# A change to a kernel

A Trainium2 kernel in raw Bass. Each change is traced through the code before it is run; then its result is given, and at the end why.

## The inputs

The reference program's inputs, by name, type and shape:

~~~text
L0_attn_x: float32 [4, 1024, 256]
L0_attn_W_kvd: float32 [256, 64]
L0_attn_b_kvd: float32 [64]
L0_attn_W_ku: float32 [64, 2048]
L0_attn_b_ku: float32 [2048]
L0_attn_W_vu: float32 [64, 2048]
L0_attn_b_vu: float32 [2048]
L0_attn_W_kr: float32 [64, 1024]
L0_attn_b_kr: float32 [1024]
L0_attn_W_qd: float32 [256, 192]
L0_attn_b_qd: float32 [192]
L0_attn_W_qu: float32 [192, 2048]
L0_attn_b_qu: float32 [2048]
L0_attn_W_qr: float32 [192, 1024]
L0_attn_b_qr: float32 [1024]
L0_attn_W_o: float32 [2048, 256]
L0_attn_b_o: float32 [256]
L0_ffn_weight: float32 [256, 256]
L0_ffn_bias: float32 [256]
~~~

## The kernel

This version passes the check below. Parts that the changes do not touch are left out, as marked.

~~~python
from contextlib import ExitStack
import numpy as np
import concourse.bass as bass
from concourse import mybir
F32 = mybir.dt.float32
F32R = mybir.dt.float32r
BF16 = mybir.dt.bfloat16
ACT = mybir.ActivationFunctionType
ALU = mybir.AluOpType
AX = mybir.AxisListType
ds = bass.ds
P = 128
NB, SEQ, HID = 4, 1024, 256
NH, HD, RD = 16, 128, 64
KVC, QC = 64, 192
NT = SEQ // P
HALF = SEQ // 2
PAIRS = NH // 2
SCALE = float(np.float32(1.0 / np.sqrt(HD + RD)))
EPS = 1e-5
MASKED = 1.0e30
LONG_SHORT = tuple((NT - 1 - n, n) for n in range(NT // 2))
BLOCKS = len(LONG_SHORT)
SCORE_ITEMS = 4
DRAIN = 3
GROUPS = 5
KEY_CHUNKS = {qt: [(c, max(256, min(HALF, (qt + 1) * P - c))) for c in range(0, (qt + 1) * P, HALF)] for qt in range(NT)}
KEY_CHUNKS[4] = [(0, 384), (384, 256)]
KEY_COLUMN = {qt: P if qt == 4 else 0 for qt in range(NT)}
assert all((long + 2) // 2 + (short + 2) // 2 == GROUPS for long, short in LONG_SHORT)
ROPE_K, QUERY_X, QUERY_Y = range(3)
PROJ_ITEMS = 3
ROPE_OPS, HI_OPS = 10, 4
LN_PIECES = 4
LN_TILES = NT // LN_PIECES
COMBINE_STEPS, REFINE_STEPS = 4, 5
PROLOGUE = (("transpose", 0, 0), ("transpose", 0, 1), ("down", 0, 0), ("down", 0, 1), ("project", 0, ROPE_K), ("project", 0, QUERY_X),
            ("project", 0, QUERY_Y), ("bias", 0, 0), ("linear", 0, 0), ("linear", 0, 1), ("natural", 0, 0), ("natural", 0, 1))
STEPS = NB * PAIRS
NEXT_PAIR = {(0, 0): (ROPE_K,), (0, 3): (QUERY_X,), (1, 1): (QUERY_Y,)}
NEXT_BATCH = {(5, 3, 0): (("transpose", 0),), (5, 3, 3): (("transpose", 1),), (6, 0, 3): (("down", 0),), (6, 1, 2): (("down", 1),),
              (6, 2, 2): (("linear", 0),), (6, 3, 2): (("linear", 1),), (7, 3, 0): (("natural", 0),), (7, 3, 2): (("natural", 1),)}
def ring_entries():
    entries = list(PROLOGUE)
    for g in range(STEPS * BLOCKS):
        m, n = divmod(g, BLOCKS)
        b, pair = divmod(m, PAIRS)
        for x in range(SCORE_ITEMS):
            if b + 1 < NB:
                entries += [(what, b + 1, k) for what, k in NEXT_BATCH.get((pair, n, x), ())]
            if m + 1 < STEPS:
                entries += [("project", m + 1, k) for k in NEXT_PAIR.get((n, x), ())]
            entries.append(("score", g, x))
    return entries
ENTRIES = ring_entries()
ITEM = {entry: i for i, entry in enumerate(ENTRIES)}
def is_block(g):
    return 0 <= g < STEPS * BLOCKS
WQ = 2 * 2 * P
WK = P
WP_COLS = 2 * WQ + 2 * WK
WV_COLS = 2 * 2 * HID
B_QU, B_KU, B_VU, B_KR, B_QR, B_DOWN = 0, NH, 2 * NH, 3 * NH, 3 * NH + PAIRS, 3 * NH + 2 * PAIRS
COLUMNS = B_DOWN + 2
LOAD_HEADS = 4
NORM_STEPS = 10
def wq_part(parts, part):
    return parts[:, part * WQ:(part + 1) * WQ].rearrange("p (a b c) -> p a b c", a=2, b=2)
def wk_part(parts, part):
    return parts[:, 2 * WQ + part * WK:][:, 0:WK]
def build(nc, x, W_kvd, b_kvd, W_ku, b_ku, W_vu, b_vu, W_kr, b_kr, W_qd, b_qd, W_qu, b_qu, W_qr, b_qr,
          W_o, b_o, W_ffn, b_ffn, cos_t, sin_t, out):
    wp_dram = nc.dram_tensor("wp_scratch", (PAIRS, P, WP_COLS), F32R).ap()
    wv_dram = nc.dram_tensor("wv_scratch", (PAIRS, P, WV_COLS), F32R).ap()
    with ExitStack() as ctx:
        def sb(name, shape, dt=F32):
            return ctx.enter_context(nc.sbuf_tensor(name, shape, dt))
        def sem(name):
            return ctx.enter_context(nc.semaphore(name))
# ... lines 80 to 107 left out
        with ExitStack() as early:
            def sb_early(name, shape, dt=F32):
                return early.enter_context(nc.sbuf_tensor(name, shape, dt))
# ... lines 111 to 121 left out
        probs_hi, probs_lo = sb("probs_hi", [P, 4, 512], F32R), sb("probs_lo", [P, 4, 512], F32R)
        u_hi = [sb(f"u_hi{w}", [P, 2 * P], F32R) for w in range(2)]
        u_pair = [sb(f"u_pair{w}", [P, 2 * P], F32R) for w in range(2)]
        acc = sb("acc", [P, NT, HID])
        q_hi.append([sb(f"q_hi1{h}", [P, SEQ], F32R) for h in range(2)])
# ... lines 127 to 129 left out
        ring = [ctx.enter_context(nc.psum_tensor(f"ring{i}", [P, SEQ], F32)) for i in range(2)]
        turn = [ctx.enter_context(nc.psum_tensor(f"turn{i}", [P, 512], F32)) for i in range(2)]
        u_ps = ctx.enter_context(nc.psum_tensor("u_ps", [P, 512], F32))
        o_ps = ctx.enter_context(nc.psum_tensor("o_ps", [P, 2, HID], F32))
# ... lines 134 to 156 left out
        evacuated = sem("evacuated")
        swap_done, rope_step, hi_step, k_lo_ready = sem("swap_done"), sem("rope_step"), sem("hi_step"), sem("k_lo_ready")
        min_ready = sem("min_ready")
        exp_ready = sem("exp_ready")
        turn_full, turned_hi, turned_ready = sem("turn_full"), sem("turned_hi"), sem("turned_ready")
        u_full, u_hi_ready, u_ready, u_copied = sem("u_full"), sem("u_hi_ready"), sem("u_ready"), sem("u_copied")
        o_full, inv_ready, acc_half, acc_ready = sem("o_full"), sem("inv_ready"), sem("acc_half"), sem("acc_ready")
        block = ctx.enter_context(nc.Block())
        SPREAD_DMAS = 4
        SWAP_DMAS = 4
        ROWS_DMAS, TURN_DMAS, ROPE_W_DMAS = 10, 4, 5
        LOADS = NH // LOAD_HEADS
        fold_ps = (u_ps[:, :], o_ps[:, :, :].rearrange("p a b -> p (a b)"))
        QA, QB, VU, KU = (slice(i * P, (i + 1) * P) for i in range(4))
        KU_BKU = slice(3 * P + 64, 4 * P + 1)
        def parts_of(p):
            return (wp, wv[0]) if p == 0 else (wp_parts[(p - 1) % 2], wv_parts[(p - 1) % 2])
        def wait_stored(engine, p):
            engine.wait_ge(parts_stored[0 if p == 0 else 1 + (p - 1) % 2], 32 * (1 if p == 0 else (p - 1) // 2 + 1))
        def slot_of(entry):
            return ITEM[entry] % 2
        def half_tiles(k):
            return slice(k * NT // 2, (k + 1) * NT // 2)
        def natural_columns(slot):
            return ring[slot][:, 0:NT // 2 * P].rearrange("p (t c) -> p t c", c=P)
        def groups_of(g):
            return [(w, qt, kt, min(2, qt + 1 - kt)) for w, qt in enumerate(LONG_SHORT[g % BLOCKS])
                    for kt in range(0, qt + 1, 2)]
        def probs_of(g, w, h):
            long, short = LONG_SHORT[g % BLOCKS]
            return probs[g % 2][h][:, (long + 1) * P * w:][:, 0:((long, short)[w] + 1) * P]
        def rope(engine, m, steps):
            slot = m % 2
            x_rows, y_rows, rows = slice(64, P), slice(0, 64), slice(0, P)
            for n in steps:
                if not (m == 0 and n == 0):
                    engine.wait_ge(rope_step, m * ROPE_OPS + n)
                if n == 0:
                    if m == 0:
                        engine.wait_ge(trig_loaded, 32)
                    engine.wait_ge(swap_done, m * (32 * SWAP_DMAS) + 16 * SWAP_DMAS)
                if n == 3:
                    engine.wait_ge(swap_done, m * (32 * SWAP_DMAS) + 32 * SWAP_DMAS)
                if m > 0 and n in (3, 9):
                    engine.wait_ge(k_lo_ready, m * 2 + (1 if n == 3 else 2))
                if n >= 8:
                    engine.wait_ge(hi_step, m * HI_OPS + n - 5)
                to, a, b, op = (
                    (k_rope[rows, :], k_rope[rows, :], cos[rows, :], ALU.mult),
                    (swapped[rows, :], swapped[rows, :], sin[rows, :], ALU.mult),
                    (k_rope[rows, :], k_rope[rows, :], swapped[rows, :], ALU.add),
                    (q_x[x_rows, :], q_x[x_rows, :], cos[x_rows, :], ALU.mult),
                    (q_y[y_rows, :], q_y[y_rows, :], cos[y_rows, :], ALU.mult),
                    (swapped[rows, :], swapped[rows, :], sin[rows, :], ALU.mult),
                    (q_x[x_rows, :], q_x[x_rows, :], swapped[x_rows, :], ALU.add),
                    (q_y[y_rows, :], q_y[y_rows, :], swapped[y_rows, :], ALU.add),
                    (q_lo[slot][0][rows, :], q_x[rows, :], q_hi[slot][0][:, :].bitcast(F32), ALU.subtract),
                    (q_lo[slot][1][rows, :], q_y[rows, :], q_hi[slot][1][:, :].bitcast(F32), ALU.subtract),
                )[n]
                engine.tensor_tensor(to, a, b, op).then_inc(rope_step, 1)
        def low_keys(engine, m, h):
            rows = (slice(64, P), slice(0, 64))[h]
            if m == 1 and h == 1:
                wait_stored(engine, PAIRS - 2)
                wait_stored(engine, PAIRS - 1)
            engine.wait_ge(rope_step, m * ROPE_OPS + (3 if m == 0 else 9 - 6 * h))
            engine.wait_ge(hi_step, m * HI_OPS + 2 - h)
            engine.tensor_tensor(k_lo[m % 2][h][rows, :], k_rope[rows, :], k_hi[m % 2][h][rows, :].bitcast(F32),
                                 ALU.subtract).then_inc(k_lo_ready, 1)
        @block.sync
        def _(sp):
            def swap(m, which):
                if which == 0:
                    sp.wait_ge(evacuated, m * PROJ_ITEMS + ROPE_K + 1)
                    if m > 0:
                        sp.wait_ge(rope_step, (m - 1) * ROPE_OPS + 8)
                else:
                    sp.wait_ge(evacuated, m * PROJ_ITEMS + PROJ_ITEMS)
                    sp.wait_ge(rope_step, m * ROPE_OPS + 3)
                for rows, source in ((0, k_rope if which == 0 else q_y), (64, k_rope if which == 0 else q_x)):
                    for a, b in ((rows, rows + 32), (rows + 32, rows)):
                        sp.dma_start(swapped[a:a + 32, :], source[b:b + 32, :]).then_inc(swap_done, 16)
            def load_wp(m):
                sp.wait_ge(ring_full, ITEM["project", m - 1, QUERY_Y] + 1)
                if m == 1:
                    wait_stored(sp, 0)
                if m < PAIRS:
                    wait_stored(sp, m)
                sp.dma_start(wp[:, :].bitcast(F32), wp_dram[ds(m % PAIRS, 1)].rearrange("a p c -> p (a c)").bitcast(F32)).then_inc(wp_loaded, 16)
            def load_wv(m):
                if m > 1:
                    sp.wait_ge(acc_ready, (m - 1) * BLOCKS * 2)
                if m < PAIRS:
                    wait_stored(sp, m)
                sp.dma_start(wv[m % 2][:, :, :, :].rearrange("p a b c -> p (a b c)").bitcast(F32),
                             wv_dram[ds(m % PAIRS, 1)].rearrange("a p c -> p (a c)").bitcast(F32)).then_inc(wv_loaded, 16)
            def load_x(b):
                sp.wait_ge(acc_ready, ((b - 1) * PAIRS + 1) * BLOCKS * 2)
                sp.dma_start(x_sb[:, :, :], x[ds(b, 1)].rearrange("a (t p) d -> p (a t) d", p=P)).then_inc(x_loaded, 16)
            def stack(b):
                sp.wait_ge(down_lo, b * 2 + 2)
                for rows, part in ((slice(0, 64), qb_kv_hi), (slice(64, P), qb_kv_lo)):
                    sp.dma_start(kv_stack[rows, :].bitcast(F32), part[64:P, :].bitcast(F32)).then_inc(stacked, 16)
                    sp.dma_start(qb_stack[rows, :].bitcast(F32), part[0:64, :].bitcast(F32)).then_inc(stacked, 16)
            def spread_keys(slot, blocks_done=None):
                if blocks_done is not None:
                    sp.wait_ge(min_ready, blocks_done * SCORE_ITEMS)
                for keys, part in ((k_hi[slot], qb_kv_hi), (k_lo[slot], qb_kv_lo)):
                    sp.dma_start(keys[0][0:64, :].bitcast(F32), part[64:P, :].bitcast(F32)).then_inc(keys_spread[slot], 16)
                    sp.dma_start(keys[1][64:P, :].bitcast(F32), part[64:P, :].bitcast(F32)).then_inc(keys_spread[slot], 16)
            def store(b, n):
                sp.wait_ge(acc_ready, (((b + 1) * PAIRS - 1) * BLOCKS + n + 1) * 2)
                for qt in LONG_SHORT[n]:
                    sp.dma_start(out[b, qt * P:(qt + 1) * P, :], acc[:, qt, :]).then_inc(stored[n], 16)
            def step(m):
                b, pair = divmod(m, PAIRS)
                if m + 1 < STEPS:
                    if pair == PAIRS - 1:
                        stack(b + 1)
                    swap(m + 1, 0)
                    if pair == PAIRS - 1:
                        spread_keys(0, m * BLOCKS)
                    if pair == 0:
                        if b == 0:
                            wait_stored(sp, PAIRS - 2)
                            wait_stored(sp, PAIRS - 1)
                        spread_keys(1, m * BLOCKS if b > 0 else None)
                    swap(m + 1, 1)
                if pair == 0 and b > 0:
                    store(b - 1, 2)
                    store(b - 1, 3)
                if m + 2 < STEPS:
                    load_wp(m + 2)
                if m + 1 < STEPS:
                    load_wv(m + 1)
                if pair == 1 and b + 1 < NB:
                    load_x(b + 1)
                if pair == PAIRS - 1:
                    store(b, 0)
                    store(b, 1)
            def load_heads(turn):
                if turn >= 2:
                    sp.wait_ge(head_turned, (turn - 1) * LOAD_HEADS)
                heads = slice(turn * LOAD_HEADS * HD, (turn + 1) * LOAD_HEADS * HD)
                for to, source in ((qu_a, W_qu[0:P, heads]), (qu_b, W_qu[P:QC, heads]), (ku, W_ku[:, heads]), (vu, W_vu[:, heads])):
                    sp.dma_start(to[turn % 2][:, :], source).then_inc(turn_loaded[turn % 2], 16)
            def load_row(to, source):
                sp.dma_start(to, source).then_inc(rows_loaded, 16)
# ... lines 305 to 324 left out
            stack(0)
            swap(0, 0)
            spread_keys(0)
            swap(0, 1)
            load_wp(1)
            for m in range(STEPS):
                step(m)
            store(NB - 1, 2)
            store(NB - 1, 3)
            for n in range(BLOCKS):
                sp.wait_ge(stored[n], 32 * NB)
        @block.gpsimd
        def _(pool):
            def residual(b):
                if b > 0:
                    pool.wait_ge(xn_ready, b * LN_PIECES)
                else:
                    pool.wait_ge(xn0_ready, 2)
                    pool.wait_ge(bias_left, 1)
                for t in range(NT):
                    pool.tensor_tensor(x_sb[:, t, :], x_sb[:, t, :], bias_out[:, :], ALU.add).then_inc(residual_ready, 1)
            def combine(b):
                mean, diff, squares = (moments[:, i, :] for i in range(3))
                done = (b - 1) * COMBINE_STEPS
                pool.wait_ge(stats_ready, b * LN_PIECES)
                pool.tensor_tensor(mean, stats[:, :, 1], stats[:, :, 4], ALU.add)
                pool.tensor_tensor(diff, stats[:, :, 1], stats[:, :, 4], ALU.subtract)
                pool.tensor_tensor(squares, stats[:, :, 2], stats[:, :, 5], ALU.add).then_inc(combine_step, 1)
                pool.wait_ge(combine_step, done + 1)
                pool.tensor_scalar(mean, mean, -0.5, None, ALU.mult)
                pool.tensor_scalar(diff, diff, 0.5, None, ALU.mult)
                pool.tensor_scalar(squares, squares, 1.0 / HID, EPS, ALU.mult, ALU.add).then_inc(combine_step, 1)
                pool.wait_ge(combine_step, done + 2)
                pool.tensor_tensor(diff, diff, diff, ALU.mult).then_inc(combine_step, 1)
                pool.wait_ge(combine_step, done + 3)
                pool.tensor_tensor(var_eps[:, :], diff, squares, ALU.add).then_inc(combine_step, 1)
                pool.wait_ge(combine_step, done + 4)
            def refine(b):
                done = (b - 1) * REFINE_STEPS
                pool.wait_ge(inverse_ready, b)
                pool.tensor_tensor(newton[:, :], rstd[:, :], rstd[:, :], ALU.mult).then_inc(refine_step, 1)
                pool.wait_ge(refine_step, done + 1)
                pool.tensor_tensor(newton[:, :], newton[:, :], var_eps[:, :], ALU.mult).then_inc(refine_step, 1)
                pool.wait_ge(refine_step, done + 2)
                pool.tensor_scalar(newton[:, :], newton[:, :], -0.5, 1.5, ALU.mult, ALU.add).then_inc(refine_step, 1)
                pool.wait_ge(refine_step, done + 3)
                pool.tensor_tensor(rstd[:, :], rstd[:, :], newton[:, :], ALU.mult).then_inc(refine_step, 1)
                pool.wait_ge(refine_step, done + 4)
                pool.tensor_tensor(shift[:, :], moments[:, 0, :], rstd[:, :], ALU.mult).then_inc(refine_step, 1)
                pool.wait_ge(refine_step, done + 5)
            def down_low(b, k):
                pool.wait_ge(down_hi, b * 2 + k + 1)
                pool.tensor_tensor((qa_lo, qb_kv_lo)[k][:, :], (down_a, down_b)[k], (qa_hi, qb_kv_hi)[k][:, :].bitcast(F32),
                                   ALU.subtract).then_inc(down_lo, 1)
                pool.wait_ge(down_lo, b * 2 + k + 1)
            def step(m):
                b, pair = divmod(m, PAIRS)
                more = b + 1 < NB
                if m + 1 == STEPS:
                    return
                rope(pool, m + 1, range(0, 3))
                low_keys(pool, m + 1, 1)
                if more and pair in (3, 4):
                    pool.wait_ge(k_lo_ready, (m + 1) * 2 + 1)
                    (combine, refine)[pair - 3](b + 1)
                rope(pool, m + 1, range(3, 8))
                if more and pair == 6:
                    pool.wait_ge(rope_step, (m + 1) * ROPE_OPS + 8)
                    down_low(b + 1, 0)
                    down_low(b + 1, 1)
                rope(pool, m + 1, range(8, 9))
                low_keys(pool, m + 1, 0)
                rope(pool, m + 1, range(9, 10))
                if more and pair == 5:
                    pool.wait_ge(rope_step, (m + 1) * ROPE_OPS + ROPE_OPS)
                    residual(b + 1)
                    pool.wait_ge(residual_ready, (b + 2) * NT)
            def rope_columns(p):
                if p >= 3:
                    wait_stored(pool, p - 2)
                to = parts_of(p)[0]
                done = p * 2
                for part in range(2):
                    for h in range(2):
                        other = slice(64 - 64 * h, P - 64 * h)
                        head = slice((p * 2 + h) * RD, (p * 2 + h + 1) * RD)
                        q_to, k_to = wq_part(to, part)[:, h, :, other], wk_part(to, part)[:, other]
                        if part == 0:
                            pool.tensor_copy(q_to, qr[:, :, head])
                            last = pool.tensor_copy(k_to, kr[:, head])
                        else:
                            pool.tensor_tensor(q_to, qr[:, :, head], wq_part(to, 0)[:, h, :, other].bitcast(F32), ALU.subtract)
                            last = pool.tensor_tensor(k_to, kr[:, head], wk_part(to, 0)[:, other].bitcast(F32), ALU.subtract)
                    last.then_inc(rope_w_ready, 1)
                    pool.wait_ge(rope_w_ready, done + part + 1)
            def store_parts(p):
                pool.wait_ge(fold_lo, p * 2 + 2)
                parts, values = parts_of(p)
                stored_p = parts_stored[0 if p == 0 else 1 + (p - 1) % 2]
                pool.dma_start(wp_dram[p].bitcast(F32), parts[:, :].bitcast(F32)).then_inc(stored_p, 16)
                pool.dma_start(wv_dram[p].bitcast(F32), values[:, :, :, :].rearrange("p a b c -> p (a b c)").bitcast(F32)).then_inc(stored_p, 16)
            pool.memset(ident[:, :], 0.0).then_inc(ident_made, 1)
            pool.wait_ge(ident_made, 1)
            pool.affine_select(out=ident[:, :], in_=ident[:, :], compare_op=ALU.not_equal, fill=1.0, base=0,
                               pattern=[[-1, P]], channel_multiplier=1).then_inc(ident_made, 1)
            def load_rope_w(to, source):
                pool.dma_start(to, source).then_inc(rope_w_loaded, 16)
            load_rope_w(qr[:, 0, :], W_qr[0:P, :])
            for rows in (slice(0, 64), slice(64, P)):
                load_rope_w(qr[rows, 1, :], W_qr[P:QC, :])
                load_rope_w(kr[rows, :], W_kr)
            pool.dma_start(ffn[:, :, :], W_ffn.rearrange("(c p) n -> p c n", p=P)).then_inc(ffn_loaded, 16)
            for i, bias in enumerate((b_o, b_ffn)):
                pool.dma_start(b_rows[:, i, :], bias.partition_broadcast(P)).then_inc(b_rows_loaded, 16)
            pool.dma_start(cos[:, :], cos_t).then_inc(trig_loaded, 16)
            pool.dma_start(sin[:, :], sin_t).then_inc(trig_loaded, 16)
            pool.memset(mask_bf[:, :], 0.0).then_inc(ident_made, 1)
            pool.memset(ones[:, :], 1.0).then_inc(ident_made, 1)
            pool.memset(nat_wc[:, :], 0.0).then_inc(ident_made, 1)
            pool.wait_ge(ident_made, 5)
            pool.affine_select(out=mask_bf[:, :], in_=mask_bf[:, :], compare_op=ALU.is_ge, fill=MASKED, base=0,
# ... lines 446 to 450 left out
            for rows in range(2):
                last = pool.tensor_scalar(qr[:, rows, :], qr[:, rows, :], -SCALE, None, ALU.mult)
            last.then_inc(rope_scaled, 1)
            pool.wait_ge(rope_scaled, 1)
# ... lines 455 to 465 left out
            store_parts(PAIRS - 1)
            for m in range(STEPS):
                step(m)
        @block.scalar
        def _(act):
            def leave(what, b, k):
                entry = (what, b, k)
                act.wait_ge(ring_full, ITEM[entry] + 1)
                full = ring[slot_of(entry)][:, :]
                if what == "transpose":
                    act.activation(xn_t[:, k, :], full, ACT.Identity).then_inc(xnt_ready, 1)
                elif what == "down":
                    act.activation((down_a, down_b)[k], full, ACT.Identity, bias=b_down[:, k:k + 1]).then_inc(down_ready, 1)
                elif what == "natural":
                    act.wait_ge(c_ready, b * 2 + k + 1)
                    act.activation(nat_full[:, half_tiles(k), :], natural_columns(slot_of(entry))[:, :, 0:KVC], ACT.Identity).then_inc(nat_left, 1)
            def project_left(m, k):
                entry = ("project", m, k)
                act.wait_ge(ring_full, ITEM[entry] + 1)
                if k == ROPE_K and m > 0:
                    act.wait_ge(k_lo_ready, m * 2)
                if m == 0:
                    act.wait_ge(fold_lo, 2)
                act.activation((k_rope, q_x, q_y)[k][:, :], ring[slot_of(entry)][:, :], ACT.Identity,
                               bias=bias_p[:, ds(m % PAIRS, 1), k]).then_inc(evacuated, 1)
            def evacuate(g, k):
                if g // BLOCKS + 1 < STEPS:
                    project_left(g // BLOCKS + 1, k)
            def next_inverse(b):
                if b < NB:
                    act.wait_ge(combine_step, b * COMBINE_STEPS)
                    act.activation(log[:, :], var_eps[:, :], ACT.Ln).then_inc(log_ready, 1)
                    act.wait_ge(log_ready, b)
                    act.activation(rstd[:, :], log[:, :], ACT.Exp, scale=-0.5).then_inc(inverse_ready, 1)
            def next_apply(b, piece):
                if b < NB:
                    act.wait_ge(refine_step, b * REFINE_STEPS)
                    for t in range(piece * LN_TILES, (piece + 1) * LN_TILES):
                        last = act.activation(xn[:, t, :], x_sb[:, t, :], ACT.Identity, scale=rstd[:, t:t + 1], bias=shift[:, t:t + 1])
                    last.then_inc(xn_ready, 1)
            def next_left(what, b, k):
                if b < NB:
                    leave(what, b, k)
            def down_high(b, k):
                act.wait_ge(down_ready, b * 2 + k + 1)
                act.activation((qa_hi, qb_kv_hi)[k][:, :], (down_a, down_b)[k], ACT.Identity).then_inc(down_hi, 1)
            def next_down_high(b, k):
                if b < NB:
                    act.wait_ge(ring_full, ITEM["project", b * PAIRS - 1, QUERY_Y] + 1)
                    down_high(b, k)
            def natural_high(b):
                act.wait_ge(nat_left, b * 2 + 2)
                act.activation(kv_nat[:, :, 0:KVC], nat_full, ACT.Identity).then_inc(nat_hi, 1)
            def high_keys_of(m):
                if m == 1:
                    wait_stored(act, PAIRS - 2)
                    wait_stored(act, PAIRS - 1)
                act.wait_ge(rope_step, m * ROPE_OPS + 3)
                for h, rows in ((1, slice(0, 64)), (0, slice(64, P))):
                    act.activation(k_hi[m % 2][h][rows, :], k_rope[rows, :], ACT.Identity).then_inc(hi_step, 1)
            def high_queries_of(m, h):
                act.wait_ge(rope_step, m * ROPE_OPS + 7 + h)
                act.activation(q_hi[m % 2][h][:, :], (q_x, q_y)[h][:, :], ACT.Identity).then_inc(hi_step, 1)
            def high_keys(g):
                if g // BLOCKS + 1 < STEPS:
                    high_keys_of(g // BLOCKS + 1)
            def high_queries(g, h):
                if g // BLOCKS + 1 < STEPS:
                    high_queries_of(g // BLOCKS + 1, h)
            def exponent(g, x):
                if not is_block(g):
                    return
                h, w = divmod(x, 2)
                act.wait_ge(min_ready, g * SCORE_ITEMS + x + 1)
                p = probs_of(g, w, h)
                r = (g * SCORE_ITEMS + x) % 8
                act.activation(p, p, ACT.Exp, scale=-1.0, bias=row_min[:, r:r + 1],
                               accum_out=row_sum[:, g % 4, w, h:h + 1]).then_inc(exp_ready, 1)
            def turned_high(g, i):
                if not is_block(g):
                    return
                width, r = groups_of(g)[i][3] * 2 * P, g * GROUPS + i
                act.wait_ge(turn_full, r + 1)
                act.activation(probs_hi[:, r % 4, 0:width], turn[r % 2][:, 0:width], ACT.Identity).then_inc(turned_hi, 1)
            def u_high(g, w):
                if is_block(g):
                    act.wait_ge(u_full, g * 2 + w + 1)
                    act.activation(u_hi[w][:, :], u_ps[:, 0:2 * P], ACT.Identity).then_inc(u_hi_ready, 1)
                if w == 1 and (g + 1) % (PAIRS * BLOCKS) == 0 and g + 1 < STEPS * BLOCKS:
                    natural_high((g + 1) // (PAIRS * BLOCKS))
            def u_again(g, w):
                if not is_block(g):
                    return
                act.wait_ge(u_hi_ready, g * 2 + w + 1)
                act.activation(u_pair[w][64:P, :], u_hi[w][0:64, :].bitcast(F32), ACT.Identity).then_inc(u_copied, 1)
            def sequence(g):
                b, pair, n = g // (PAIRS * BLOCKS), g // BLOCKS % PAIRS, g % BLOCKS
                if n == 0:
                    evacuate(g, ROPE_K)
                    turned_high(g - 1, 0)
                    u_again(g - 2, 0)
                    u_high(g - 2, 1)
                    turned_high(g - 1, 1)
                    if pair == 4:
                        next_inverse(b + 1)
                    turned_high(g - 1, 2)
                    if pair == 5:
                        next_apply(b + 1, 1)
                    turned_high(g - 1, 3)
                    exponent(g, 0)
                    exponent(g, 1)
                    u_high(g - 1, 0)
                    u_again(g - 2, 1)
                    exponent(g, 2)
                    turned_high(g - 1, 4)
                    u_again(g - 1, 0)
                    if pair == 6:
                        next_left("down", b + 1, 0)
                    evacuate(g, QUERY_X)
                    turned_high(g, 0)
                    turned_high(g, 1)
                    exponent(g, 3)
                    high_keys(g)
                    if pair == 5:
                        next_apply(b + 1, 2)
                    evacuate(g, QUERY_Y)
                    u_high(g - 1, 1)
                    turned_high(g, 2)
                elif n == 1:
                    exponent(g, 0)
                    u_again(g - 2, 1)
                    if pair == 6:
                        next_down_high(b + 1, 0)
                        next_left("down", b + 1, 1)
                    turned_high(g - 1, 3)
                    exponent(g, 1)
                    exponent(g, 2)
                    turned_high(g - 1, 4)
                    u_high(g - 1, 0)
                    turned_high(g, 0)
                    if pair == 5:
                        next_apply(b + 1, 3)
                    u_again(g - 1, 0)
                    if pair == 4:
                        next_apply(b + 1, 0)
                    exponent(g, 3)
                    u_high(g - 1, 1)
                    turned_high(g, 1)
                    turned_high(g, 2)
                elif n == 2:
                    exponent(g, 0)
                    turned_high(g - 1, 3)
                    if pair == 6:
                        next_down_high(b + 1, 1)
                    u_again(g - 2, 1)
                    exponent(g, 1)
                    exponent(g, 2)
                    turned_high(g - 1, 4)
                    if pair == 5:
                        next_left("transpose", b + 1, 0)
                    if pair == 7:
                        next_left("natural", b + 1, 0)
                    u_high(g - 1, 0)
                    exponent(g, 3)
                    turned_high(g, 0)
                    u_again(g - 1, 0)
                    high_queries(g, 0)
                    u_high(g - 1, 1)
                    turned_high(g, 1)
                else:
                    exponent(g, 0)
                    turned_high(g - 1, 2)
                    high_queries(g, 1)
                    if pair == 7:
                        next_left("natural", b + 1, 1)
                    exponent(g, 1)
                    turned_high(g - 1, 3)
                    if pair == 5:
                        next_left("transpose", b + 1, 1)
                    u_again(g - 2, 1)
                    turned_high(g - 1, 4)
                    exponent(g, 2)
                    u_high(g - 1, 0)
                    exponent(g, 3)
            def head_turned_high(i):
                act.wait_ge(head_turned, i + 1)
                if i >= 2:
                    act.wait_ge(fold_full, i - 1)
                act.activation(turned[i % 2][:, 4 * P:4 * P + 1], cols[:, B_KU + i:B_KU + i + 1], ACT.Identity)
                act.activation(turned[i % 2][:, 0:4 * P], turn[i % 2][:, :], ACT.Identity).then_inc(turned_w_ready, 1)
            def folded_high(i):
                p, h = divmod(i, 2)
                act.wait_ge(fold_full, i + 1)
                if p >= 3 and h == 0:
                    wait_stored(act, p - 2)
                f, (parts, values) = fold_ps[i % 2], parts_of(p)
                folded = f[:, 0:130].rearrange("p (b c) -> p b c", b=2)[:, :, 0:64]
                act.activation(wq_part(parts, 0)[:, h, :, 64 * h:64 * h + 64], folded, ACT.Identity, scale=-SCALE)
                act.activation(values[:, h, 0, :], f[:, 256:512], ACT.Identity)
                act.activation(values[0:64, h, 1, :], f[0:64, 256:512], ACT.Identity).then_inc(fold_hi, 1)
            def first_inverse():
                act.wait_ge(norm_step, 5)
                act.activation(log[:, :], var_eps[:, :], ACT.Ln).then_inc(norm_log, 1)
                act.wait_ge(norm_log, 1)
                act.activation(rstd[:, :], log[:, :], ACT.Exp, scale=-0.5).then_inc(norm_inverse, 1)
            def first_apply():
                act.wait_ge(norm_step, NORM_STEPS)
                for t in range(NT // 2, NT):
                    last = act.activation(xn[:, t, :], x_sb[:, t, :], ACT.Identity, scale=rstd[:, t:t + 1], bias=shift[:, t:t + 1])
                last.then_inc(xn0_ready, 1)
            act.preload_act_table_set("natural_log_exp_and_others")
            for c in range(2):
                act.dma_start(wo[:, c * LOAD_HEADS:(c + 1) * LOAD_HEADS, :],
                              W_o[c * LOAD_HEADS * P:(c + 1) * LOAD_HEADS * P, :].rearrange("(h p) n -> p h n", p=P)).then_inc(wo_loaded[c], 16)
            act.wait_ge(cols_ready, 1)
            head_turned_high(0)
            head_turned_high(1)
            first_inverse()
            for i in range(NH):
                folded_high(i)
                if i + 2 < NH:
                    head_turned_high(i + 2)
                if i == 0:
                    first_apply()
                elif i == 1:
                    leave("transpose", 0, 0)
                    leave("transpose", 0, 1)
                elif i == 2:
                    for k in range(2):
                        leave("down", 0, k)
                        down_high(0, k)
                elif i == 5:
                    for k in (ROPE_K, QUERY_X, QUERY_Y):
                        project_left(0, k)
                elif i == 7:
# ... lines 701 to 705 left out
            leave("natural", 0, 1)
            for g in range(STEPS * BLOCKS + DRAIN):
                sequence(g)
        @block.vector
        def _(dve):
            def leave(what, b, k):
                entry = (what, b, k)
                if what == "natural":
                    dve.wait_ge(ring_full, ITEM[entry] + 1)
                    dve.tensor_tensor(c_t[b % 2][:, half_tiles(k), :], natural_columns(slot_of(entry))[:, :, KVC:KVC + NH],
                                      c0[:, :].unsqueeze(1).to_broadcast([P, NT // 2, NH]), ALU.add).then_inc(c_ready, 1)
                elif what == "linear":
                    dve.wait_ge(residual_ready, b * NT + NT)
                    dve.wait_ge(ring_full, ITEM[entry] + 1)
                    some = half_tiles(k)
                    dve.tensor_tensor(x_sb[:, some, :], ring[slot_of(entry)][:, :].rearrange("p (t n) -> p t n", n=HID), x_sb[:, some, :],
                                      ALU.add).then_inc(linear_ready, 1)
            def next_left(what, b, k):
                if b < NB:
                    leave(what, b, k)
            def first_down_low(k):
                dve.wait_ge(down_hi, k + 1)
                dve.tensor_tensor((qa_lo, qb_kv_lo)[k][:, :], (down_a, down_b)[k], (qa_hi, qb_kv_hi)[k][:, :].bitcast(F32),
                                  ALU.subtract).then_inc(down_lo, 1)
            def next_statistics(b, piece):
                if b < NB:
                    if piece == 0:
                        dve.wait_ge(x_loaded, b * 16)
                    for t in range(piece * LN_TILES, (piece + 1) * LN_TILES):
                        last = dve.bn_stats(stats[:, t, :], x_sb[:, t, :])
                    last.then_inc(stats_ready, 1)
            def natural_low(b):
                dve.wait_ge(nat_hi, b + 1)
                dve.tensor_tensor(kv_nat[:, :, KVC:2 * KVC], nat_full, kv_nat[:, :, 0:KVC].bitcast(F32), ALU.subtract).then_inc(nat_ready, 1)
            def minimum(g, x):
                if not is_block(g):
                    return
                h, w = divmod(x, 2)
# ... lines 744 to 752 left out
            def turned_low(g, i):
                if not is_block(g):
                    return
                width, r = groups_of(g)[i][3] * 2 * P, g * GROUPS + i
                dve.wait_ge(turned_hi, r + 1)
                dve.tensor_tensor(probs_lo[:, r % 4, 0:width], turn[r % 2][:, 0:width],
                                  probs_hi[:, r % 4, 0:width].bitcast(F32), ALU.subtract).then_inc(turned_ready, 1)
            def u_low(g, w):
                if is_block(g):
                    dve.wait_ge(u_hi_ready, g * 2 + w + 1)
                    dve.tensor_tensor(u_pair[w][0:64, :], u_ps[0:64, 0:2 * P], u_hi[w][0:64, :].bitcast(F32), ALU.subtract).then_inc(u_ready, 1)
                if w == 1 and (g + 1) % (PAIRS * BLOCKS) == 0 and g + 1 < STEPS * BLOCKS:
                    natural_low((g + 1) // (PAIRS * BLOCKS))
            def invert_sums(g):
                if not is_block(g):
                    return
                dve.wait_ge(exp_ready, (g + 1) * SCORE_ITEMS)
                dve.reciprocal(row_inv[:, g % 4, :, :], row_sum[:, g % 4, :, :]).then_inc(inv_ready, 1)
            def accumulate(g, w, h):
                if not is_block(g):
                    return
                b, pair, n = g // (PAIRS * BLOCKS), g // BLOCKS % PAIRS, g % BLOCKS
                qt, done = LONG_SHORT[n][w], g * 2 + w + 1
                inv, start = row_inv[:, g % 4, w, h:h + 1], acc
                if h == 0:
# ... lines 778 to 783 left out
                    dve.wait_ge(inv_ready, g + 1)
                    dve.wait_ge(o_full, done)
                else:
                    dve.wait_ge(acc_half, done)
# ... lines 788 to 875 left out
            def bias_columns():
                dve.wait_ge(cols_full, 1)
                dve.tensor_copy(cols[:, :], turn[0][:, 0:COLUMNS]).then_inc(cols_ready, 1)
                dve.wait_ge(cols_ready, 1)
                dve.tensor_copy(bias_p[:, :, ROPE_K], cols[:, B_KR:B_KR + PAIRS])
                for rows, k in ((slice(64, P), QUERY_X), (slice(0, 64), QUERY_Y)):
                    dve.tensor_scalar(bias_p[rows, :, k], cols[rows, B_QR:B_QR + PAIRS], -SCALE, None, ALU.mult)
                dve.tensor_tensor(bprod[:, :], cols[:, B_QU:B_QU + NH], cols[:, B_KU:B_KU + NH], ALU.mult).then_inc(bias_step, 1)
            def first_moments():
# ... lines 885 to 893 left out
                dve.wait_ge(norm_step, 2)
                dve.tensor_scalar(mean, mean, -0.5, None, ALU.mult)
                dve.tensor_scalar(diff, diff, 0.5, None, ALU.mult)
                dve.tensor_scalar(squares, squares, 1.0 / HID, EPS, ALU.mult, ALU.add).then_inc(norm_step, 1)
                dve.wait_ge(norm_step, 3)
# ... lines 899 to 916 left out
            def folded_low(i):
                p, h = divmod(i, 2)
                to = slice(64 * h, 64 * h + 64)
                f, (parts, values) = fold_ps[i % 2], parts_of(p)
                chunks = f[:, 0:130].rearrange("p (b c) -> p b c", b=2)
                dve.wait_ge(fold_hi, i + 1)
                dve.scalar_tensor_tensor(out=wq_part(parts, 1)[:, h, :, to], in0=chunks[:, :, 0:64], scalar=-SCALE,
                                         in1=wq_part(parts, 0)[:, h, :, to].bitcast(F32), op0=ALU.mult, op1=ALU.subtract)
                dve.tensor_tensor(values[64:P, h, 1, :], f[64:P, 256:512], values[64:P, h, 0, :].bitcast(F32), ALU.subtract)
                dve.tensor_scalar(bias_p[to, p:p + 1, QUERY_X + h], f[to, 130:131], -SCALE, None, ALU.mult)
                dve.tensor_scalar(wc_a[:, i:i + 1], chunks[:, 0, 64:65], SCALE, None, ALU.mult)
                dve.tensor_scalar(nat_wc[0:64, KVC + i:KVC + i + 1], chunks[0:64, 1, 64:65], SCALE, None, ALU.mult).then_inc(fold_lo, 1)
            def binary_ffn():
                dve.wait_ge(ffn_loaded, 16)
                dve.tensor_reduce(alpha[:, :], ffn[:, :, :], AX.X, ALU.add, apply_absolute_value=True).then_inc(ffn_step, 1)
                dve.tensor_scalar(ffn_bin[:, :, :], ffn[:, :, :], 0.0, 2.0, ALU.is_ge, ALU.mult).then_inc(ffn_step, 1)
                dve.wait_ge(ffn_step, 2)
                dve.tensor_scalar(alpha[:, :], alpha[:, :], 1.0 / HID, None, ALU.mult).then_inc(ffn_step, 1)
                dve.wait_ge(ffn_step, 3)
                for o in range(2):
# ... lines 937 to 942 left out
            def value_bias(load):
                dve.wait_ge(wo_loaded[load], 16)
                for h in range(load * LOAD_HEADS, (load + 1) * LOAD_HEADS):
                    bias = cols[:, B_VU + h:B_VU + h + 1]
                    if h == 0:
                        dve.tensor_scalar(bias_acc[:, :], wo[:, h, :], bias, None, ALU.mult).then_inc(bias_step, 1)
                    else:
                        dve.wait_ge(bias_step, h + 1)
                        dve.scalar_tensor_tensor(out=bias_acc[:, :], in0=wo[:, h, :], scalar=bias, in1=bias_acc[:, :], op0=ALU.mult,
                                                 op1=ALU.add).then_inc(bias_step, 1)
            def output_bias():
                dve.wait_ge(b_rows_loaded, 32)
                dve.tensor_tensor(bias_out[:, :], b_rows[:, 0, :], b_rows[:, 1, :], ALU.add).then_inc(bias_step, 1)
            def bias_leave():
                entry = ("bias", 0, 0)
                full = ring[slot_of(entry)]
                dve.wait_ge(bias_step, NH + 2)
                dve.wait_ge(ring_full, ITEM[entry] + 1)
                dve.tensor_tensor(bias_out[:, :], full[:, 0:HID], bias_out[:, :], ALU.add)
                dve.tensor_scalar(c0[:, :], full[:, HID:HID + NH], SCALE, None, ALU.mult)
                dve.tensor_copy(ffn_t[:, :, :].rearrange("p a c -> p (a c)"), full[:, HALF:SEQ]).then_inc(bias_left, 1)
            bias_columns()
# ... lines 965 to 967 left out
            for i in range(NH):
# ... lines 969 to 978 left out
                elif i == 5:
                    rope(dve, 0, range(0, 3))
                elif i == 6:
                    value_bias(3)
# ... lines 983 to 986 left out
                elif i == 8:
                    rope(dve, 0, range(3, 8))
                elif i == 9:
                    bias_leave()
                elif i == 11:
                    rope(dve, 0, range(8, ROPE_OPS))
                elif i >= 14:
                    leave("linear", 0, i - 14)
            dve.wait_ge(bias_left, 1)
            leave("natural", 0, 0)
            leave("natural", 0, 1)
            for g in range(STEPS * BLOCKS + DRAIN):
                sequence(g)
        @block.tensor
        def _(pe):
# ... lines 1002 to 1019 left out
            def begin(what, b, k):
                if b == NB:
                    return
                entry = (what, b, k)
# ... lines 1024 to 1085 left out
            def project(g, k):
                if g // BLOCKS + 1 < STEPS:
                    project_pair(g // BLOCKS + 1, k)
            def mask(g, x):
                if not is_block(g):
                    return
                qt, entry = LONG_SHORT[g % BLOCKS][x % 2], ("score", g, x)
                slot_left(entry)
                pe.matmul(ring[slot_of(entry)][:, KEY_COLUMN[qt] + qt * P:KEY_COLUMN[qt] + (qt + 1) * P], ident_bf[:, :], mask_bf[:, :],
                          start=True, stop=False, skip_group_check=True)
            def scores(g, x, c):
                if not is_block(g):
                    return
                h, w = divmod(x, 2)
# ... lines 1100 to 1106 left out
                masked = c == len(KEY_CHUNKS[qt]) - 1
                pe.matmul(to, qh, kh[:, keys], start=not masked, stop=False, skip_group_check=masked)
                pe.matmul(to, qh, kl[:, keys], start=False, stop=False, skip_group_check=masked)
                mm = pe.matmul(to, ql, kh[:, keys], start=False, stop=True, skip_group_check=masked)
                if masked:
                    mm.then_inc(ring_full, 1)
            def turn_group(g, i, *masked):
                if not is_block(g):
                    for block_g, x in masked:
                        mask(block_g, x)
# ... lines 1117 to 1132 left out
            def weigh_group(g, i):
                if not is_block(g):
                    return
                w, qt, first_kt, tiles = groups_of(g)[i]
# ... lines 1137 to 1148 left out
            def output(g, w):
                if not is_block(g):
                    return
                m, n = divmod(g, BLOCKS)
# ... lines 1153 to 1155 left out
                pe.wait_ge(u_ready, count + 1)
                pe.wait_ge(u_copied, count + 1)
                if count > 0:
                    pe.wait_ge(acc_ready, count)
                for h in range(2):
                    head = slice(h * P, (h + 1) * P)
                    pe.matmul(o_ps[:, h, :], u_hi[w][:, head], wv[slot][:, h, 0, :], start=True, stop=False)
                    mm = pe.matmul(o_ps[:, h, :], u_pair[w][:, head], wv[slot][:, h, 1, :], start=False, stop=True)
                mm.then_inc(o_full, 1)
            def head_ready(g, h):
                if not is_block(g):
                    return
                m = g // BLOCKS
                b, pair = divmod(m, PAIRS)
                if pair < 2 and h == 0:
                    pe.wait_ge(keys_spread[m % 2], (b + 1) * (16 * SPREAD_DMAS))
                pe.wait_ge(rope_step, m * ROPE_OPS + ROPE_OPS - 1 + h)
                pe.wait_ge(hi_step, m * HI_OPS + HI_OPS - 1 + h)
                pe.wait_ge(k_lo_ready, m * 2 + 2)
            def sequence(g):
                b, pair, n = g // (PAIRS * BLOCKS), g // BLOCKS % PAIRS, g % BLOCKS
# ... lines 1177 to 1288 left out
            def fold(i):
                pe.wait_ge(turned_w_ready, i + 1)
                if i % LOAD_HEADS == 0:
                    pe.wait_ge(wo_loaded[i // LOAD_HEADS], 16)
                if i >= 2:
                    pe.wait_ge(fold_lo, i - 1)
                w, f = turned[i % 2], fold_ps[i % 2]
                pe.matmul(f[:, 0:65], w[:, QA], w[:, KU_BKU], start=True, stop=True)
                pe.matmul(f[:, 65:130], w[:, QB], w[:, KU_BKU], start=True, stop=True)
                pe.matmul(f[:, 130:131], w[:, KU], cols[:, B_QU + i:B_QU + i + 1], start=True, stop=True)
                pe.matmul(f[:, 256:512], w[:, VU], wo[:, i, :], start=True, stop=True).then_inc(fold_full, 1)
# ... lines 1300 to 1335 left out
            begin("natural", 0, 1)
            for g in range(STEPS * BLOCKS + DRAIN):
                sequence(g)
_INS = ["L0_attn_x", "L0_attn_W_kvd", "L0_attn_b_kvd", "L0_attn_W_ku", "L0_attn_b_ku", "L0_attn_W_vu", "L0_attn_b_vu",
        "L0_attn_W_kr", "L0_attn_b_kr", "L0_attn_W_qd", "L0_attn_b_qd", "L0_attn_W_qu", "L0_attn_b_qu", "L0_attn_W_qr",
        "L0_attn_b_qr", "L0_attn_W_o", "L0_attn_b_o", "L0_ffn_weight", "L0_ffn_bias"]
def rope_tables():
    steps = np.arange(0, RD, 2, dtype=np.float32) / np.float32(RD)
    inv_freq = np.float32(1.0) / np.power(np.float32(10000.0), steps, dtype=np.float32)
    angle = np.arange(SEQ, dtype=np.float32)[None, :] * inv_freq[:, None]
    cos, sin = np.cos(angle), np.sin(angle)
    return np.concatenate([cos] * 4, 0), np.concatenate([-sin, sin, -sin, sin], 0)
def kernel(**inputs):
# ... lines 1349 to 1354 left out
    for name, a in given:
        a = np.ascontiguousarray(a)
        arrays[f"in_{name}"] = a
        args.append(nc.dram_tensor(f"in_{name}", a.shape, mybir.dt.from_np(a.dtype), kind="ExternalInput").ap())
    out = nc.dram_tensor("out_0", (NB, SEQ, HID), F32, kind="ExternalOutput").ap()
# ... lines 1360 to 1363 left out
~~~

## The check

Each version is built for the chip and then run in the instruction-level simulator with its race detector on. The run must end, and the outputs must be finite and agree with the reference within bounds. A version can fail by a data race, a semaphore race, a deadlock, NaN or inf, wrong values, a read of memory that it has not written, or a refusal by the build. The simulator fills memory that was never written with NaN and refuses most reads of bytes that still belong to an earlier tile. The race detector takes semaphore waits and drains, with what follows from them, as order. Queue order serves between TensorE's matmuls and transposes, except in the row-tile case below; on another engine it does not order a compute instruction's write after an earlier compute instruction's read, whatever the distance. It also counts as data races, when nothing orders them, two engines on one PSUM bank and 32-partition quadrant, reads included; two matmuls from different row tiles of one tiling mode into one bank and quadrant; and two Pool instructions in which different Q7 cores both read or both write the same 16 partitions, the cores being counted from each operand's start partition. A wait on an engine's compute instruction covers its earlier compute instructions. Most reads of SBUF or PSUM bytes last written under another tensor's name are refused, padding included.

## Change 1, to the kernel above

~~~diff
--- before.py
+++ after.py
@@ -377,17 +377,39 @@
                 pool.tensor_tensor((qa_lo, qb_kv_lo)[k][:, :], (down_a, down_b)[k], (qa_hi, qb_kv_hi)[k][:, :].bitcast(F32),
                                    ALU.subtract).then_inc(down_lo, 1)
                 pool.wait_ge(down_lo, b * 2 + k + 1)
+            def u_again(g, w):
+                if not is_block(g):
+                    return
+                pool.wait_ge(u_hi_ready, g * 2 + w + 1)
+                if g >= 1:
+                    pool.wait_ge(o_full, g * 2 + w - 1)
+                pool.tensor_copy(u_pair[w][64:P, :], u_hi[w][0:64, :].bitcast(F32)).then_inc(u_copied, 1)
             def step(m):
                 b, pair = divmod(m, PAIRS)
-                more = b + 1 < NB
+                more, g = b + 1 < NB, m * BLOCKS
+                u_again(g - 2, 0)
+                u_again(g - 2, 1)
                 if m + 1 == STEPS:
-                    return
-                rope(pool, m + 1, range(0, 3))
+                    for later in range(g - 1, STEPS * BLOCKS):
+                        for w in range(2):
+                            u_again(later, w)
+                    return
+                rope(pool, m + 1, range(0, 1))
+                u_again(g - 1, 0)
+                rope(pool, m + 1, range(1, 3))
                 low_keys(pool, m + 1, 1)
+                u_again(g - 1, 1)
                 if more and pair in (3, 4):
                     pool.wait_ge(k_lo_ready, (m + 1) * 2 + 1)
                     (combine, refine)[pair - 3](b + 1)
-                rope(pool, m + 1, range(3, 8))
+                rope(pool, m + 1, range(3, 4))
+                u_again(g, 0)
+                rope(pool, m + 1, range(4, 5))
+                u_again(g, 1)
+                rope(pool, m + 1, range(5, 7))
+                u_again(g + 1, 0)
+                rope(pool, m + 1, range(7, 8))
+                u_again(g + 1, 1)
                 if more and pair == 6:
                     pool.wait_ge(rope_step, (m + 1) * ROPE_OPS + 8)
                     down_low(b + 1, 0)
@@ -553,17 +575,11 @@
                     act.activation(u_hi[w][:, :], u_ps[:, 0:2 * P], ACT.Identity).then_inc(u_hi_ready, 1)
                 if w == 1 and (g + 1) % (PAIRS * BLOCKS) == 0 and g + 1 < STEPS * BLOCKS:
                     natural_high((g + 1) // (PAIRS * BLOCKS))
-            def u_again(g, w):
-                if not is_block(g):
-                    return
-                act.wait_ge(u_hi_ready, g * 2 + w + 1)
-                act.activation(u_pair[w][64:P, :], u_hi[w][0:64, :].bitcast(F32), ACT.Identity).then_inc(u_copied, 1)
             def sequence(g):
                 b, pair, n = g // (PAIRS * BLOCKS), g // BLOCKS % PAIRS, g % BLOCKS
                 if n == 0:
                     evacuate(g, ROPE_K)
                     turned_high(g - 1, 0)
-                    u_again(g - 2, 0)
                     u_high(g - 2, 1)
                     turned_high(g - 1, 1)
                     if pair == 4:
@@ -575,10 +591,8 @@
                     exponent(g, 0)
                     exponent(g, 1)
                     u_high(g - 1, 0)
-                    u_again(g - 2, 1)
                     exponent(g, 2)
                     turned_high(g - 1, 4)
-                    u_again(g - 1, 0)
                     if pair == 6:
                         next_left("down", b + 1, 0)
                     evacuate(g, QUERY_X)
@@ -593,7 +607,6 @@
                     turned_high(g, 2)
                 elif n == 1:
                     exponent(g, 0)
-                    u_again(g - 2, 1)
                     if pair == 6:
                         next_down_high(b + 1, 0)
                         next_left("down", b + 1, 1)
@@ -605,7 +618,6 @@
                     turned_high(g, 0)
                     if pair == 5:
                         next_apply(b + 1, 3)
-                    u_again(g - 1, 0)
                     if pair == 4:
                         next_apply(b + 1, 0)
                     exponent(g, 3)
@@ -617,7 +629,6 @@
                     turned_high(g - 1, 3)
                     if pair == 6:
                         next_down_high(b + 1, 1)
-                    u_again(g - 2, 1)
                     exponent(g, 1)
                     exponent(g, 2)
                     turned_high(g - 1, 4)
@@ -628,7 +639,6 @@
                     u_high(g - 1, 0)
                     exponent(g, 3)
                     turned_high(g, 0)
-                    u_again(g - 1, 0)
                     high_queries(g, 0)
                     u_high(g - 1, 1)
                     turned_high(g, 1)
@@ -642,7 +652,6 @@
                     turned_high(g - 1, 3)
                     if pair == 5:
                         next_left("transpose", b + 1, 1)
-                    u_again(g - 2, 1)
                     turned_high(g - 1, 4)
                     exponent(g, 2)
                     u_high(g - 1, 0)
~~~

### Trace

**Step 1. Hunks.**
- Hunk 1a: a new Pool `u_again(g, w)` waits `u_hi_ready` and `o_full`, copies `u_hi[w][0:64, :]` (viewed F32) into `u_pair[w][64:P, :]` (F32R, 256 columns) and increments `u_copied`.
- Hunk 1b: Pool `step(m)` sets `g = 4m`, splits the `rope` ranges and places eight `u_again` calls among them; the last step gets a tail loop.
- Hunk 2: the ScalarE `u_again` and the call (g-2,0) at n == 0 go.
- Hunks 3 to 8: the remaining ScalarE calls at n == 0, 1, 2, 3 go.

**Step 2. Counts.**
- Pool order in step m: (4m-2,0), (4m-2,1), (4m-1,0), (4m-1,1), (4m,0), (4m,1), (4m+1,0), (4m+1,1).
- m=0: negative blocks are skipped; blocks 0 and 1 take `u_copied` to 4. m=1 covers blocks 2 to 5 and reaches 12. m=30 ends at block 121.
- m=31: blocks 122, then `range(123, 128)`; the total is 256.
- Copy (g,w) is increment 2g+w+1. The line defining `count` in `output` is left out; the printed wait is `u_copied >= count + 1`, beside `u_ready`, which rises once per (g,w). One engine increments in ascending order, so each value has one meaning.

**Step 3. Operand legality.** Both operands are SBUF, so Pool's lack of a PSUM port is not touched. Start partitions are 0 and 64, 64 rows each. `rope_columns` already has `pool.tensor_copy(q_to, qr[:, :, head])` writing slices that are read back through `.bitcast(F32)`, which suggests an F32R destination; the declarations are left out. On an input at partition 0 with an output at partition 64 on Pool, the Trainium skill does not say; the printed lines show no refusal.

**Step 4. The copy's own buffers.**
- Read of `u_hi[w]`: `pool.wait_ge(u_hi_ready, g * 2 + w + 1)` follows ScalarE's write in `u_high`. Ordered.
- Write of `u_pair[w][64:P]` against `output(g-1, w)`, which reads it: that matmul brings `o_full` to 2(g-1)+w+1 = 2g+w-1, the value waited for. For (1,0) it is 1, for (127,1) it is 254. Closed by that wait.
- Next overwrite of `u_hi[w]` by `u_high(g+1, w)` against the Pool read: `u_high` waits only `u_full`. `output(g, w)` waits `u_copied`, so a `u_full` increment behind `output(g, w)` on TensorE would order it. TensorE's `sequence` and `weigh_group` are left out; this stays open.

**Step 5. Waits removed from ScalarE.** Each call carried `act.wait_ge(u_hi_ready, ...)`, a wait on ScalarE's own earlier instructions. It also stood between `turned_high` writes of `probs_hi[:, r % 4]` and later ones, but those wait `turn_full`, whose guards in `turn_group` are left out. Nothing can be concluded from the printed lines.

**Step 6. Does the new Pool order close a cycle?** Step 0, with g = 0:
- rope 0, 1, 2 of m=1 need `swap_done` after `evacuate(0, ROPE_K)`. `low_keys(1, 1)` needs `hi_step >= 5`, from `high_keys(0)` in ScalarE's sequence(0), which needs `rope_step >= 13`. That wait lies before the first copy.
- `u_again(0,0)` needs `u_high(0,0)` in ScalarE's sequence(1). Ahead of it are `exponent(1, 0..2)` and `turned_high`, none waiting on Pool. `u_again(0,1)` and `u_again(1,0)` need `u_high(0,1)` (end of sequence(1)) and `u_high(1,0)` (sequence(2)).
- `high_queries(2, 0)` waits `rope_step >= 10 + 7`, that is rope 6, issued before `u_again(1,0)`. Then `u_high(1,1)` follows and frees `u_again(1,1)`.
- `high_queries(3, 1)` needs rope 7, issued before `u_again(1,1)`. Rope 8 and 9 then get `hi_step` 7 and 8.
- Next step: `u_again(2,0)` needs `u_high(2,0)` in sequence(3), `u_again(2,1)` needs `u_high(2,1)` in sequence(4) behind `evacuate(4, ROPE_K)`, which waits `k_lo_ready >= 4`, met by `low_keys(1, 0)` at the end of step 0.
- Middle, m=10 (g=40): `u_again(39,0)` needs `u_high(39,0)`, before `high_keys(40)`. `low_keys(11,1)` precedes `u_again(39,1)`, whose `u_high(39,1)` comes after `high_keys(40)` and `evacuate(40, QUERY_Y)`.

The ScalarE and Pool chain resolves. TensorE's position of `output` is left out.

**Step 7. Pool neighbours of each copy.** The check counts cores from each operand's start partition. The Trainium skill, "GPSIMD Engine Reference", warns that consecutive Pool instructions are no barrier between Q7 cores and that one which reads partitions a different core wrote in the preceding one needs a wait on the completion semaphore.
- A copy reads partitions 0-63 with cores 0-3 and writes partitions 64-127 with cores 0-3.
- rope 0, 1, 2, 5, 8, 9 start at 0 over 128 rows: partitions 64-79 are written by core 4. A copy writes them by core 0. rope 4 and 7 (`y_rows`) start at 0 and write 0-63. rope 3 and 6 (`x_rows`) start at 64 and agree with the copy on writes; they read 64-127 only.
- `rope` waits only `rope_step`, `swap_done`, `k_lo_ready`, `hi_step`. No Pool instruction waits `u_copied`.

**Step 8. Step 0 by hand.** Order: rope 3, copy (0,0), rope 4, copy (0,1), rope 5.
- Copy (0,0) beside rope 3: both write 64-127 with cores 0-3. Copy (0,0) and rope 4: both read 0-63 with cores 0-3, writes disjoint.
- Rope 5 is `swapped[rows, :] * sin`, rows 0 to 128, writing 64-79 by core 4. Copy (0,1) writes 64-79 by core 0. Is the copy ordered before it? Rope 5 waits `rope_step >= 15`, the completion of rope 4. A wait on a compute instruction covers its engine's earlier compute instructions: copy (0,0) is covered, copy (0,1) was issued after rope 4 and is not.
- Is rope 5 ordered before the copy? It is issued later, so no.
- The tensors differ (`swapped`, `u_pair[1]`), but the check words this rule over the same 16 partitions and both-write by different cores, not over bytes.

**Step 9. Does the passing order obey that reading?** `rope` serialises every op by `rope_step`. `low_keys(m, 0)` (start 64) follows rope 8 and waits `rope_step >= 10m + 9`, although it reads only `k_rope` and `k_hi`. Rope 9 waits `k_lo_ready >= 2m + 2`, rope 3 waits `2m + 1`, and `combine` waits `k_lo_ready`, none with a shared buffer. These waits order exactly the start-64 instructions against start-0 ones, which fits the rule across tensors. The copies have no such wait.

**Step 10. Other pairs.** Copy (1,1) is followed by rope 8, which waits `rope_step >= 18` (rope 7) and `hi_step >= 7`, neither behind the copy. At m=1, copy (2,1) precedes rope 0 with its wait at 20; rope 0 precedes copy (3,0), which waits no `rope_step`. With pair 3, `combine` follows copy (g-1,1) after a `k_lo_ready` wait whose increment lies before the copy.

**Step 11. Weighing.** Counts and the visible wait chain close (steps 2, 6); steps 4 and 5 leave points on unseen lines. The unordered pair copy (0,1) and rope 5 arises in step 0 on every schedule, and step 10 repeats the pattern. A build refusal of the shifted F32R copy would come earlier but has no printed support. The forecast is a data race between Pool cores.

Verdict before the run: it fails with a data race (chance of passing: 14 in 100).

### Result

The version failed with a data race.

~~~text
RaceCondition: Serialization hazard (Pool instruction with Q7 core 0 writing SBUF partitions 64-79 then Pool instruction with Q7 core 4 writing SBUF partitions 64-79): the earlier instruction is Pool instruction #121 and engine Pool is only synchronized with Pool instructions through #120 when the current instruction issues; two Q7 cores both reading, or both writing, the same 16 SBUF partitions at the same time can corrupt data and hang the Pool engine (seen on trn2 hardware). Make the Pool engine wait for the earlier instruction's completion before it issues the current one.
Earlier instruction:
I-896 :  PL TensorCopy wait:S[u_hi_ready]>=2 out=[dt.float32r@u_pair1_set+16384:[[256, 64], [1, 256]]] in=[dt.float32@u_hi1_set:[[256, 64], [1, 256]]]  update:S[u_copied]++1
Current instruction:
I-898 :  PL TensorTensor wait:S[rope_step]>=15 out=[dt.float32@swapped_set:[[1024, 128], [1, 1024]]] in=[dt.float32@swapped_set:[[1024, 128], [1, 1024]], dt.float32@sin_set:[[1024, 128], [1, 1024]]] op=AluOpType.mult  update:S[rope_step]++1
~~~

## Trying a fix

Step 8 found it: Pool #121 is copy (0,1) into `u_pair1`, and `rope_step>=15` on `swapped` reaches only #120. Needed: a `u_copied` wait after every copy, in `u_again`; step 10's reverse pairs need `rope_step` waits after ropes 9 and 0, before the copies.

~~~diff
--- before.py
+++ after.py
@@ -385,7 +385,10 @@
                     pool.wait_ge(o_full, g * 2 + w - 1)
                 pool.tensor_copy(u_pair[w][64:P, :], u_hi[w][0:64, :].bitcast(F32)).then_inc(u_copied, 1)
+                pool.wait_ge(u_copied, g * 2 + w + 1)
             def step(m):
                 b, pair = divmod(m, PAIRS)
                 more, g = b + 1 < NB, m * BLOCKS
+                if m > 0:
+                    pool.wait_ge(rope_step, m * ROPE_OPS + ROPE_OPS)
                 u_again(g - 2, 0)
                 u_again(g - 2, 1)
@@ -396,4 +399,5 @@
                     return
                 rope(pool, m + 1, range(0, 1))
+                pool.wait_ge(rope_step, (m + 1) * ROPE_OPS + 1)
                 u_again(g - 1, 0)
                 rope(pool, m + 1, range(1, 3))
~~~

Each copy now completes before the next Pool compute, and ropes 9 and 0 complete before the copies behind them. At the other copies, the instruction in front uses cores 0-3 on the shared partitions. The new waits name increments already issued on Pool, so they add no cross-engine cycle. The remaining risk lies in left-out TensorE lines: the place of `output`, and the reuse of `u_hi` and `probs_hi` once the ScalarE waits are gone. A pass is more likely than not. Chance of passing: 77 in 100.

The patched version passed the check.

The patch cures the fault: the patched version passed, though it was not run on a chip. No hunk was run alone, so the two `rope_step` waits are not separately proven. The try credits rope 9 to "step 10's reverse pairs"; step 10 names only rope 0 before copy (3,0). The try also calls a `u_copied` wait after every copy needed, which is too strong: the rule needs that order only against later Pool instructions in which different cores both write or both read the same partitions. The copies stay on Pool, but the wait in `u_again` gives up harmless overlap, such as copy (0,0) beside rope 4.

## Why change 1 failed

The rule comes from the message and the check: two Q7 cores must not both write, or both read, the same 16 partitions unordered, with cores counted from each operand's start partition and whatever the tensor. Before the change this copy ran on ScalarE, and Pool's rope and low-key work was ordered through `rope_step` and `k_lo_ready`.

The message reports corruption and hangs on trn2.

The trace in hindsight. The forecast was right, and step 8 decided it.

Step 7 is false in "waits only `rope_step`, `swap_done`, `k_lo_ready`, `hi_step`": `rope` also waits `trig_loaded` at m == 0, though Pool calls it only for m of 1 and above. Step 9 is false in "exactly the start-64 instructions against start-0 ones": the wait before `combine` follows `low_keys(pool, m + 1, 1)`, and both start at partition 0.

The build accepted the copy, settling step 3. Steps 2, 4, 5 and 6 rested partly on left-out lines. The patched version passed with `u_high` unchanged and without the ScalarE waits that the change removed. Under the check, the left-out lines therefore supply the order that steps 4 and 5 left open, and no deadlock arises.

To carry over. When an instruction moves onto Pool among other Pool work, count the Q7 cores from each operand's start partition. Check that semaphore waits or drains, or what follows from them, order it against every earlier or later Pool instruction, next to it or not, with which different cores both write or both read the same 16 partitions, even in different tensors.
